# Moving the candidate-gate scan output to another PSUM bank and reordering the VectorE slot program around it

A Trainium2 kernel in raw Bass, reviewed for correctness before it was run.

## The reference

~~~python
import numpy as np
import jax
import jax.numpy as jnp
def _softmax(x, axis=-1):
    return jax.nn.softmax(x, axis=axis)
def _gelu(x):
    return jax.nn.gelu(x, approximate=True)
def _silu(x):
    return jax.nn.silu(x)
def _sigmoid(x):
    return jax.nn.sigmoid(x)
def _layernorm(x, axis=-1, eps=1e-05):
    m = jnp.mean(x, axis=axis, keepdims=True)
    v = jnp.var(x, axis=axis, keepdims=True)
    return (x - m) / jnp.sqrt(v + eps)
def _scatter_add(tgt, idx, src, axis=0):
    return tgt.at[idx].add(src)
def _segment_sum(src, seg, n):
    return jax.ops.segment_sum(src, seg, n)
kernel_name = 'mk_cond_resid_d2_seqx_r4_e79b26'
def setup_inputs(seed: int=0):
    np.random.seed(seed)
    _w = jnp.asarray
    def _rec_inputs():
        import jax
        import jax.numpy as jnp
        _rk = jax.random.key(seed)
        x = -0.0003929 + 0.9999 * jax.random.normal(jax.random.fold_in(_rk, 1), (2, 1024, 256), jnp.float32)
        _lenS = 1024 - jax.random.randint(jax.random.fold_in(_rk, 7), (2,), 0, max(1, 1024 // 4) + 1, jnp.int32)
        _lenS2 = 1024 - jax.random.randint(jax.random.fold_in(_rk, 8), (2,), 0, max(1, 1024 // 4) + 1, jnp.int32)
        cond_1024 = 0.00513981 + 1.0024 * jax.random.normal(jax.random.fold_in(_rk, 11), (2, 256), jnp.float32)
        return (x, cond_1024)
    x, cond_1024 = _rec_inputs()
    def _L0_cond_setup():
        import jax, jax.numpy as jnp
        import numpy as np
        EMBED = 256
        HID = 256
        B, T = (32, 128)
        def _gru_layer(x, Wih, Whh, bih, bhh):
            H = Whh.shape[1]
            xg = jnp.einsum('bti,gi->tbg', x, Wih) + bih
            def step(h, xt):
                hg = h @ Whh.T + bhh
                xr, xz, xn = jnp.split(xt, 3, axis=-1)
                hr, hz, hn = jnp.split(hg, 3, axis=-1)
                r = jax.nn.sigmoid(xr + hr)
                z = jax.nn.sigmoid(xz + hz)
                n = jnp.tanh(xn + r * hn)
                h_new = (1.0 - z) * n + z * h
                return (h_new, h_new)
            h0 = jnp.zeros((x.shape[0], H), dtype=x.dtype)
            _, ys = jax.lax.scan(step, h0, xg)
            return jnp.transpose(ys, (1, 0, 2))
        key = jax.random.key(seed)
        ks = jax.random.split(key, 16)
        s_in = 1.0 / np.sqrt(EMBED)
        s_h = 1.0 / np.sqrt(HID)
        return {'x': jax.random.normal(ks[0], (B, T, EMBED), jnp.float32), 'context': jax.random.normal(ks[1], (B, HID), jnp.float32), 'W_in': jax.random.uniform(ks[2], (HID, EMBED), jnp.float32, -s_in, s_in), 'b_in': jax.random.uniform(ks[3], (HID,), jnp.float32, -s_in, s_in), 'Wih0': jax.random.uniform(ks[4], (3 * HID, HID), jnp.float32, -s_h, s_h), 'Whh0': jax.random.uniform(ks[5], (3 * HID, HID), jnp.float32, -s_h, s_h), 'bih0': jax.random.uniform(ks[6], (3 * HID,), jnp.float32, -s_h, s_h), 'bhh0': jax.random.uniform(ks[7], (3 * HID,), jnp.float32, -s_h, s_h), 'Wih1': jax.random.uniform(ks[8], (3 * HID, HID), jnp.float32, -s_h, s_h), 'Whh1': jax.random.uniform(ks[9], (3 * HID, HID), jnp.float32, -s_h, s_h), 'bih1': jax.random.uniform(ks[10], (3 * HID,), jnp.float32, -s_h, s_h), 'bhh1': jax.random.uniform(ks[11], (3 * HID,), jnp.float32, -s_h, s_h), 'W_out': jax.random.uniform(ks[12], (EMBED, HID), jnp.float32, -s_h, s_h), 'b_out': jax.random.uniform(ks[13], (EMBED,), jnp.float32, -s_h, s_h), 'W_gate': jax.random.uniform(ks[14], (HID, HID), jnp.float32, -s_h, s_h), 'b_gate': jax.random.uniform(ks[15], (HID,), jnp.float32, -s_h, s_h)}
    _L0_cond_all = _L0_cond_setup()
    _L0_cond_in = {k: v for k, v in _L0_cond_all.items() if k in ('W_in', 'b_in', 'Wih0', 'Whh0', 'bih0', 'bhh0', 'Wih1', 'Whh1', 'bih1', 'bhh1', 'W_out', 'b_out', 'W_gate', 'b_gate')}
    del _L0_cond_all
    def _L1_cond_setup():
        import jax, jax.numpy as jnp
        import numpy as np
        D, HS, HE, E, K = (256, 512, 256, 8, 2)
        B, T = (4, 256)
        N_SHARED = 1
        key = jax.random.key(seed)
        ks = jax.random.split(key, 9)
        g = lambda k, shape, s: jax.random.normal(k, shape, jnp.float32) * s
        return {'x': g(ks[0], (B, T, D), 1.0), 't_emb': g(ks[1], (B, D), 1.0), 'router_W': g(ks[2], (2 * D, E), 0.01), 'router_bias': jnp.zeros((E,), jnp.float32), 'w1': g(ks[3], (D, HS), 0.02), 'w3': g(ks[4], (D, HS), 0.02), 'w2': g(ks[5], (HS, D), 0.02), 'W1e': g(ks[6], (E, D, HE), 0.02), 'W2e': g(ks[7], (E, HE, D), 0.02)}
    _L1_cond_all = _L1_cond_setup()
    _L1_cond_in = {k: v for k, v in _L1_cond_all.items() if k in ('router_W', 'router_bias', 'w1', 'w3', 'w2', 'W1e', 'W2e')}
    del _L1_cond_all
    return {'x': x, 'cond_1024': cond_1024, 'L0_cond_W_in': _L0_cond_in['W_in'], 'L0_cond_b_in': _L0_cond_in['b_in'], 'L0_cond_Wih0': _L0_cond_in['Wih0'], 'L0_cond_Whh0': _L0_cond_in['Whh0'], 'L0_cond_bih0': _L0_cond_in['bih0'], 'L0_cond_bhh0': _L0_cond_in['bhh0'], 'L0_cond_Wih1': _L0_cond_in['Wih1'], 'L0_cond_Whh1': _L0_cond_in['Whh1'], 'L0_cond_bih1': _L0_cond_in['bih1'], 'L0_cond_bhh1': _L0_cond_in['bhh1'], 'L0_cond_W_out': _L0_cond_in['W_out'], 'L0_cond_b_out': _L0_cond_in['b_out'], 'L0_cond_W_gate': _L0_cond_in['W_gate'], 'L0_cond_b_gate': _L0_cond_in['b_gate'], 'L1_cond_router_W': _L1_cond_in['router_W'], 'L1_cond_router_bias': _L1_cond_in['router_bias'], 'L1_cond_w1': _L1_cond_in['w1'], 'L1_cond_w3': _L1_cond_in['w3'], 'L1_cond_w2': _L1_cond_in['w2'], 'L1_cond_W1e': _L1_cond_in['W1e'], 'L1_cond_W2e': _L1_cond_in['W2e']}
def reference(x, cond_1024, L0_cond_W_in, L0_cond_b_in, L0_cond_Wih0, L0_cond_Whh0, L0_cond_bih0, L0_cond_bhh0, L0_cond_Wih1, L0_cond_Whh1, L0_cond_bih1, L0_cond_bhh1, L0_cond_W_out, L0_cond_b_out, L0_cond_W_gate, L0_cond_b_gate, L1_cond_router_W, L1_cond_router_bias, L1_cond_w1, L1_cond_w3, L1_cond_w2, L1_cond_W1e, L1_cond_W2e):
    import jax
    import jax.numpy as jnp
    def _L0_cond_ref(x, context, W_in, b_in, Wih0, Whh0, bih0, bhh0, Wih1, Whh1, bih1, bhh1, W_out, b_out, W_gate, b_gate):
        import jax, jax.numpy as jnp
        import numpy as np
        EMBED = 256
        HID = 256
        B, T = (32, 128)
        def _gru_layer(x, Wih, Whh, bih, bhh):
            H = Whh.shape[1]
            xg = jnp.einsum('bti,gi->tbg', x, Wih) + bih
            def step(h, xt):
                hg = h @ Whh.T + bhh
                xr, xz, xn = jnp.split(xt, 3, axis=-1)
                hr, hz, hn = jnp.split(hg, 3, axis=-1)
                r = jax.nn.sigmoid(xr + hr)
                z = jax.nn.sigmoid(xz + hz)
                n = jnp.tanh(xn + r * hn)
                h_new = (1.0 - z) * n + z * h
                return (h_new, h_new)
            h0 = jnp.zeros((x.shape[0], H), dtype=x.dtype)
            _, ys = jax.lax.scan(step, h0, xg)
            return jnp.transpose(ys, (1, 0, 2))
        ctx = context[:, None, :]
        mixed = jnp.tanh(jnp.einsum('bte,he->bth', x, W_in) + b_in + ctx)
        h1 = _gru_layer(mixed, Wih0, Whh0, bih0, bhh0)
        h2 = _gru_layer(h1, Wih1, Whh1, bih1, bhh1)
        gate = jax.nn.sigmoid(jnp.einsum('bh,gh->bg', context, W_gate) + b_gate)
        gated = gate[:, None, :] * h2 + h2
        return jnp.einsum('bth,eh->bte', gated, W_out) + b_out
    def _L1_cond_ref(x, t_emb, router_W, router_bias, w1, w3, w2, W1e, W2e):
        import jax, jax.numpy as jnp
        import numpy as np
        D, HS, HE, E, K = (256, 512, 256, 8, 2)
        B, T = (4, 256)
        N_SHARED = 1
        Bb, Tt, C = x.shape
        xf = x.reshape(-1, C)
        tf = jnp.broadcast_to(t_emb[:, None, :], (Bb, Tt, C)).reshape(-1, C)
        N = xf.shape[0]
        shared = jax.nn.silu(xf @ w1) * (xf @ w3) @ w2
        s = jax.nn.sigmoid((jnp.concatenate([xf, tf], axis=-1) @ router_W).astype(jnp.float32))
        sel_scores = s + router_bias
        _, topk_idx = jax.lax.top_k(sel_scores, K)
        s_sel = jnp.take_along_axis(s, topk_idx, axis=1)
        denom = s_sel.sum(axis=1, keepdims=True)
        gates = jnp.where(denom > 1e-09, s_sel / (denom + 1e-09), 1.0 / K).astype(x.dtype)
        combine = jnp.zeros((N, E), x.dtype).at[jnp.arange(N)[:, None], topk_idx].add(gates)
        h = jax.nn.gelu(jnp.einsum('nc,ech->enh', xf, W1e), approximate=False)
        y = jnp.einsum('enh,ehc->enc', h, W2e)
        routed = jnp.einsum('ne,enc->nc', combine, y)
        return ((shared + routed) / (N_SHARED + K)).reshape(Bb, Tt, C)
    x = x + _L0_cond_ref(x, cond_1024, L0_cond_W_in, L0_cond_b_in, L0_cond_Wih0, L0_cond_Whh0, L0_cond_bih0, L0_cond_bhh0, L0_cond_Wih1, L0_cond_Whh1, L0_cond_bih1, L0_cond_bhh1, L0_cond_W_out, L0_cond_b_out, L0_cond_W_gate, L0_cond_b_gate)
    x = x + _L1_cond_ref(x, cond_1024, L1_cond_router_W, L1_cond_router_bias, L1_cond_w1, L1_cond_w3, L1_cond_w2, L1_cond_W1e, L1_cond_W2e)
    return x
_drawn_inputs = setup_inputs
def setup_inputs(seed=0):
    import zlib
    import numpy as np
    out = dict(_drawn_inputs(seed))
    spreads = {'L1_cond_router_bias': (0.0, 0.587)}
    factors = {'L0_cond_b_in': 8.0,
     'L0_cond_bih0': 3.219,
     'L0_cond_bhh0': 8.0,
     'L0_cond_bhh1': 3.757,
     'L0_cond_W_gate': 3.904,
     'L0_cond_b_gate': 60.505,
     'L1_cond_router_W': 8.0,
     'L1_cond_w1': 7.059,
     'L1_cond_w3': 6.929,
     'L1_cond_w2': 6.919,
     'L1_cond_W1e': 4.468,
     'L1_cond_W2e': 4.341}
    for name, (base, spread) in spreads.items():
        noise = np.random.default_rng([zlib.crc32(name.encode()), seed]).standard_normal(out[name].shape)
        drawn = base * np.exp(spread * noise) if base else spread * noise
        out[name] = jnp.asarray(drawn.astype(out[name].dtype))
    for name, factor in factors.items():
        out[name] = (out[name] * factor).astype(out[name].dtype)
    return out
~~~

## The kernel before

This version passed the check below.

Parts that the change does not touch are left out, as marked.

~~~python
from contextlib import ExitStack
import concourse.bass as bass
from concourse import mybir
from concourse.alu_op_type import AluOpType as ALU
ACT = mybir.ActivationFunctionType
AX = mybir.AxisListType
F32 = mybir.dt.float32
P = 128
B, T, D = 2, 1024, 256
KT = D // P
NQ = 4
U = D // NQ
UB = U // 32
NGATE = 4
CH = 16
ROWS = CH * B
GROUPS = 6 * [8 * CH] + [7 * CH, 5 * CH, 4 * CH]
LAG = CH + 3
SHORT = 56 * CH
ELT = 4
ROW = 2 + UB * ELT
STEP = B * ROW
HS, E, HE = 512, 8, 256
TB = 512
TG = max(GROUPS) * B
SH = HS // P
UNITS = [("s", i) for i in range(SH)] + [("e", i) for i in range(E)]
def places_biases(t):
    return CH <= t < T - CH
def r_first(l, t):
    s = t + LAG * l
    return s % CH not in ((0, 4, 8, 12) if s >= SHORT else (4, 12))
def projection_pieces(l):
    return {4: 0, 12: 1} if l == 0 else {0: 0, 1: 1}
def mixing_pieces():
    free = [s for s in range(1, GROUPS[0]) if s % CH > 2]
    pieces = [(i, q, kt) for i in range(KT, KT * B * T // TB) for q in range(2) for kt in range(KT)]
    return dict(zip(free, pieces))
class Mixture:
    def __init__(self, first, steps, window):
        self.first, self.end, self.steps, self.window = first, first + steps, steps, window
        self.begin = self.end + LAG + 5
        self.sparse = window >= GROUPS[0]
        self.pieces = range(2 if steps > 5 * CH else 1)
        self.y_done = f"y{KT - 1}{self.pieces[-1]}"
        self.ops = {k: [] for k in ("pe", "act", "dve")}
        self.when, self.value, self.engine, self.signals = {}, {}, {}, {}
    def transfer(self, name, after, took):
        self.when[name], self.engine[name], self.value[name] = self.when[after] + took, "spread", 32
        self.signals[name] = after
    def add(self, engine, name, waits, issue, beside=False, even=False):
        last = self.ops[engine][-1][0] if self.ops[engine] else -1
        gap = lambda w: 2 if engine == "pe" and self.engine[w] != "pe" else 0 if engine != "pe" and self.engine[w] == "pe" else 1
        h = max([self.when[w] + gap(w) for w in waits] + [last + (0 if beside else 1)])
        while self.busy(engine, h) or even and self.sparse and h % 2:
            h += 1
        assert h < 2 * self.window, (name, h)
        done_before = [n for n, e in self.engine.items() if e == engine and self.half(n) == h // self.window]
        self.when[name], self.engine[name], self.value[name] = h, engine, len(done_before) + 1
        self.ops[engine].append((h, name, waits, issue))
    def busy(self, engine, h):
        j, part = (h // 2 + self.begin) % CH, h % 2
        if engine == "pe":
            return j in projection_pieces(part ^ 1) or part == 1 and (self.sparse or self.window > 5 * CH and j % 8 != 6)
        if engine == "act":
            return ((j - LAG) if part else j) % CH == 2 or self.sparse and part == 1
        return (j, part) in ((13, 0), (1, 1), (2, 1))
    def half(self, name):
        return self.when[self.signals.get(name, name)] // self.window
    def total(self, engine, half):
        return sum(1 for n, e in self.engine.items() if e == engine and self.half(n) == half)
    def past_half(self, engine, half):
        mine = [o for o in self.ops[engine] if o[0] // self.window == half]
        late = [k for k, o in enumerate(mine) if any(self.half(w) != half for w in o[2])]
        if late or half == 0:
            k = max(late, default=0)
            return half, k + 1, mine[k][0]
        before = [o for o in self.ops[engine] if o[0] // self.window == half - 1]
        return half - 1, len(before), before[-1][0]
    def past_slot(self, half):
        return max(max(self.past_half(k, half)[2] for k in self.ops), half * self.window) // 2
def gru_moe_kernel(nc, a, out):
    with ExitStack() as ctx:
        def sb(name, *shape):
            return ctx.enter_context(nc.sbuf_tensor(name, list(shape), F32))
        def sem(name):
            return ctx.enter_context(nc.semaphore(name))
        w_in = sb("w_in", P, KT, D)
        w_x = [sb(f"w_x{l}", P, KT, NQ, 3 * U) for l in range(2)]
        w_h = [sb(f"w_h{l}", P, KT, NQ, 3 * U) for l in range(2)]
        biases = [sb(f"biases{l}", P, NGATE * U) for l in range(2)]
        w_out = sb("w_out", P, KT, D)
        w_gate = sb("w_gate", P, KT, D)
        w_r = sb("w_r", P, 2 * KT, E)
        w_1 = sb("w_1", P, KT, HS)
        w_3 = sb("w_3", P, KT, HS)
        w_2 = sb("w_2", P, SH, D)
        w_1e = sb("w_1e", P, E, KT, HE)
        w_2e = sb("w_2e", P, E, KT, D)
        b_in = sb("b_in", P, KT)
        b_out = sb("b_out", P, KT)
        b_gate = sb("b_gate", P, KT)
        b_r = sb("b_r", E, 1)
        cond = sb("cond", P, KT, B)
        ones = sb("ones", P, ROWS)
        x_t = sb("x_t", P, KT, T * B)
        mixed = sb("mixed", P, KT, T * B + ROWS)
        hist = sb("hist", P, KT, ROWS + T * B)
        w_b = [hist[:, 0, l * NQ * NGATE * U:(l + 1) * NQ * NGATE * U].rearrange("p (q u) -> p q u", q=NQ) for l in range(2)]
        in_bias = sb("in_bias", P, KT, B)
        gate_th = sb("gate_th", P, KT, B)
        gate1 = sb("gate1", P, KT, B)
        b_gate_half = sb("b_gate_half", P, KT)
        r_bias = sb("r_bias", E, B)
        stage = [sb(f"stage{l}", P, KT, ROWS) for l in range(2)]
        cells = [sb(f"cells{l}", P, CH * STEP) for l in range(2)]
        factors = [sb(f"factors{l}", P, STEP) for l in range(2)]
        r_pre = [sb(f"r_pre{l}", P, ROWS, UB) for l in range(2)]
        z_pre = [sb(f"z_pre{l}", P, ROWS, UB) for l in range(2)]
        n_second = [[sb(f"n_second{l}_{p}", P, ROWS, UB, 3) for p in range(2)] for l in range(2)]
        x2 = sb("x2", P, KT, TG)
        y = sb("y", P, KT, TG)
        NB = TG // 32
        score_th = sb("score_th", E, TG)
        scores = sb("scores", 32, 2, TG)
        by_tok = sb("by_tok", 32, 2, NB, 32)
        order = sb("order", 32, E)
        top = sb("top", 32, NB)
        rest = sb("rest", 32, NB, E)
        equal = sb("equal", 32, NB, E)
        lead = sb("lead", 32, NB)
        mask = sb("mask", 32, NB, E)
        sel = sb("sel", 32, NB, E)
        denom = sb("denom", 32, NB)
        big = sb("big", 32, NB)
        recip = sb("recip", 32, NB)
        tie = sb("tie", 32, NB)
        comb = sb("comb", 32, NB, 32)
        comb_t = sb("comb_t", P, TG)
        c_all = sb("c_all", P, E, TG)
        act_t = [sb(f"act_t{i}", P, KT, TG) for i in range(2)]
        mid = sb("mid", P, 2, TG)
        hid = [sb(f"hid{i}", P, KT, TG) for i in range(2)]
        weights = nc.dram_tensor("weights", (E, TG), F32, kind="Internal").ap()
        banks = [ctx.enter_context(nc.psum_tensor(f"bank{i}", [P, 512], F32)) for i in range(8)]
        r_sums = [[banks[l][:, p * U:(p + 1) * U] for p in range(2)] for l in range(2)]
        sums = [[banks[2 + l][:, p * NGATE * U:(p + 1) * NGATE * U] for p in range(2)] for l in range(2)]
        acc = banks[4][:, :].rearrange("p (m n) -> p m n", m=KT)
        ups = [banks[5 + i][:, :].rearrange("p (m n) -> p m n", n=TG) for i in range(2)]
        n_scan = [banks[l][:, 2 * U:2 * U + 3 * B * UB] for l in range(2)]
        n_first = [banks[7][:, 3 * ROWS * UB * l:3 * ROWS * UB * (l + 1)].rearrange("p (r b e) -> p r b e", b=UB, e=3) for l in range(2)]
        s_ld = sem("s_ld")
        s_xld = [sem(f"s_xld{i}") for i in range(B * T // TB)]
        s_bld = sem("s_bld")
        s_wld = [sem(f"s_wld{l}") for l in range(2)]
        s_mld = sem("s_mld")
        s_set = sem("s_set")
        s_bias = sem("s_bias")
        s_zero = sem("s_zero")
        s_mps = sem("s_mps")
        s_cps = sem("s_cps")
        s_mix = sem("s_mix")
        s_gate = sem("s_gate")
        s_stg = sem("s_stg")
        s_bps = sem("s_bps")
        s_bsb = sem("s_bsb")
        s_x0 = sem("s_x0")
        s_hist = sem("s_hist")
        KINDS = ("r", "pe", "turn", "for_n", "n", "for_h", "h", "pool", "bias", "x", "xn", "go")
        sets = [[{k: sem(f"s_{k}{l}_{p}") for k in KINDS} for p in range(2)] for l in range(2)]
        m_sets = [{k: sem(f"m_{k}_{p}") for k in ("pe", "dve", "act", "spread", "out", "go")} for p in range(2)]
        def numbers(semaphores):
            nums = [s.num for s in semaphores.values()]
            assert nums == list(range(nums[0], nums[0] + len(nums)))
            return range(nums[0], nums[0] + len(nums))
        first_loads = [(w_in, "w_in"), (b_in, "b_in"), (cond, "cond"), (w_gate, "w_gate"), (b_gate, "b_gate"), (w_r, "w_r")]
        gru_loads = [[(w_x[l], f"w_x{l}"), (w_h[l], f"w_h{l}")] for l in range(2)]
        late_loads = [(w_out, "w_out"), (w_1, "w_1"), (w_3, "w_3"), (w_2, "w_2"), (w_1e, "w_1e"), (w_2e, "w_2e"),
                      (b_out, "b_out"), (b_r, "b_r")]
        NTB = B * T // TB
        def load_x(sp, nb):
            sp.dma_start(x_t[:, :, nb * TB:(nb + 1) * TB], a["x_t"][:, :, nb * TB:(nb + 1) * TB]).then_inc(s_xld[nb], 16)
        def own_rows(j):
            return slice(B * j, B * j + B)
        def cell_part(ap, e):
            return ap.rearrange("p (r x) -> p r x", x=ROW)[:, :, 2 + e::ELT]
        def step_rows(l, j):
            return cells[l][:, j * STEP:(j + 1) * STEP]
        def step_cells(l, j, first=2):
            return cells[l][:, j * STEP + first:(j + 1) * STEP - 2 + first]
        def held(l):
            return cell_part(cells[l][:], 1).rearrange("p r k -> p k r")
        def state_tile(l, j, kt):
            return held(l)[:, kt, 0:B * (j + 1)]
        def schedule(s0, n):
            for s in range(s0, s0 + n):
                yield s, (s if s < T else None), (s - LAG if 0 <= s - LAG < T else None)
        def by_columns(pe, ps, w, x, start, stop):
            for g in range(NQ):
                strip = slice(32 * g, 32 * g + 32)
                mm = pe.matmul(ps[strip], w[:, strip], x, start=start, stop=stop, tile_position=(0, 32 * g),
                               skip_group_check=True)
            return mm
        def feature_tile(w, m):
            return w[:, m * P:(m + 1) * P]
        def mix_input(pe, i, q, kt):
            nb, m = divmod(i, KT)
            if q == kt == 0:
                if m == 0:
                    pe.wait_ge(s_xld[nb], 16)
                if i >= 3:
                    pe.wait_ge(s_mix, B * (i - 2))
            at = TB // 2 * q
            mm = by_columns(pe, banks[4 + i % 3][:, at:at + TB // 2], feature_tile(w_in[:, kt], m),
                            x_t[:, kt, nb * TB + at:nb * TB + at + TB // 2], q == kt == 0, kt == KT - 1)
            if q == 1 and kt == KT - 1:
                mm.then_inc(s_mps, 1)
        def place_biases(pe, l):
            for p in range(2):
                for g in range(NQ):
                    strip = slice(32 * g, 32 * g + 32)
                    pe.matmul(sums[l][p][strip], ones[:, :], w_b[l][:, g, :], start=p == 0, stop=False,
                              tile_position=(0, 32 * g), skip_group_check=True)
                    mm = pe.matmul(r_sums[l][p][strip], ones[:, :], w_b[l][:, g, 2 * U:3 * U], start=p == 0, stop=False,
                                   tile_position=(0, 32 * g), skip_group_check=True)
            mm.then_inc(s_bps, 1)
        def project_all(pe, l, p, kt):
            for g in range(NQ):
                mm = pe.matmul(sums[l][p][32 * g:32 * g + 32, U:], stage[l][:, kt, :], w_x[l][:, kt, g, :],
                               start=False, stop=False, tile_position=(0, 32 * g), skip_group_check=True)
            return mm
        def recur(pe, l, t):
            p, j = t // CH % 2, t % CH
            s = sets[l][p]
            if j:
                pe.wait_ge(s["h"], j)
            elif t >= CH:
                pe.wait_ge(sets[l][1 - p]["h"], CH)
            if j == 0:
                pe.wait_ge(sets[l][1 - p]["xn"], 1)
            if j == CH - 1 and (l == 0 or t < T - 1):
                pe.wait_ge(s["go"], 1)
            if r_first(l, t):
                for kt in range(KT):
                    for g in range(NQ):
                        mm = pe.matmul(r_sums[l][p][32 * g:32 * g + B * (j + 1)], state_tile(l, j, kt), w_h[l][:, kt, g, 2 * U:],
                                       start=False, stop=False, tile_position=(0, 32 * g), skip_group_check=True)
                mm.then_inc(s["r"], 1)
            if j == 3 and places_biases(t):
                pe.wait_ge(s["bias"], 1)
            width = 2 * U if r_first(l, t) else 3 * U
            for kt in range(KT):
                for g in range(NQ):
                    mm = pe.matmul(sums[l][p][32 * g:32 * g + B * (j + 1), 0:width], state_tile(l, j, kt), w_h[l][:, kt, g, 0:width],
                                   start=False, stop=False, tile_position=(0, 32 * g), skip_group_check=True)
            mm.then_inc(s["pe"], 1)
        def project_at(pe, l, s, staged):
            kt = projection_pieces(l)[s % CH]
            p = s // CH % 2
            t = s if l == 0 else s - 1 - LAG
            if kt == 0:
                pe.wait_ge(sets[0][p]["pool"], staged)
                if l == 1 and s // CH == 1:
                    pe.wait_ge(s_wld[1], 16 * len(gru_loads[1]))
                if t >= CH:
                    pe.wait_ge(sets[l][p]["bias"], 1)
            if t >= 0:
                pe.wait_ge(sets[l][p]["turn"], 2 * (t % CH) + 2)
            mm = project_all(pe, l, 1 - p, kt)
            if kt == KT - 1:
                mm.then_inc(sets[l][p]["x"], 1)
        def pe_slots(pe, s0, n, base):
            for s, t0, t1 in schedule(s0, n):
                j = s % CH
                if t0 is not None:
                    recur(pe, 0, t0)
                if s in MIXING:
                    mix_input(pe, *MIXING[s])
                if j in projection_pieces(1) and CH <= s < T + CH:
                    project_at(pe, 1, s, 1)
                mixture_at(pe, "pe", s, 0, base)
                if t1 is not None:
                    recur(pe, 1, t1)
                if j in projection_pieces(0) and s < T - CH:
                    project_at(pe, 0, s, 2)
                mixture_at(pe, "pe", s, 1, base)
        def blocks(ap):
            return ap.rearrange("p (b i) -> p b i", i=32)
        def take_r(v, l, p):
            v.tensor_copy(r_sums[l][p], sums[l][p][:, 2 * U:3 * U])
        def take_n(v, l, p):
            v.transpose(n_second[l][p][:, :, :, 2].rearrange("p i b -> p b i"),
                        blocks(sums[l][p][:, 3 * U:])).then_inc(sets[l][1 - p]["xn"], 1)
        def dve_turn_r(v, l, t):
            p, j = t // CH % 2, t % CH
            s = sets[l][p]
            if r_first(l, t):
                v.wait_ge(s["r"], sum(r_first(l, i) for i in range(t - j, t + 1)))
                at = r_sums[l][p]
            else:
                v.wait_ge(s["pe"], j + 1)
                at = sums[l][p][:, 2 * U:3 * U]
            if j == CH - 1 and t < T - 1:
                v.wait_ge(s["go"], 1)
            v.transpose(r_pre[l][:].rearrange("p i b -> p b i"), blocks(at)).then_inc(s["turn"], 1)
        def dve_turn_nz(v, l, t):
            p, j = t // CH % 2, t % CH
            s = sets[l][p]
            v.wait_ge(s["pe"], j + 1)
            if j == 0:
                v.wait_ge(sets[l][1 - p]["xn"], 1)
            v.transpose(n_first[l][:, :, :, 2].rearrange("p i b -> p b i"), blocks(sums[l][p][:, 0:U])).then_inc(s["for_n"], 1)
            v.transpose(z_pre[l][:].rearrange("p i b -> p b i"), blocks(sums[l][p][:, U:2 * U])).then_inc(s["turn"], 1)
        def dve_n(v, l, t):
            p, j = t // CH % 2, t % CH
            s = sets[l][p]
            own = own_rows(j)
            v.wait_ge(s["for_n"], 2 * (j + 1))
            v.tensor_tensor_scan(n_scan[l], n_first[l][:, own].rearrange("p i b e -> p (i b e)"),
                                 n_second[l][p][:, own].rearrange("p i b e -> p (i b e)"), 0.0, ALU.mult, ALU.add)\
                .then_inc(s["n"], 1)
        def dve_h(v, l, t):
            p, j = t // CH % 2, t % CH
            s = sets[l][p]
            v.wait_ge(s["for_h"], 2 * (j + 1))
            if j == CH // 2:
                v.wait_ge(s["pool"], 1)
            v.tensor_tensor_scan(step_cells(l, (j + 1) % CH, 0), factors[l][:, 2:], step_cells(l, j), 0.0, ALU.mult, ALU.add)\
                .then_inc(s["h"], 1)
        def dve_slots(v, s0, n, base):
            for s, t0, t1 in schedule(s0, n):
                c, j = divmod(s, CH)
                p = c % 2
                if t0 is not None and r_first(0, t0):
                    dve_turn_r(v, 0, t0)
                if 0 <= s - 1 - LAG < T:
                    dve_h(v, 1, s - 1 - LAG)
                if t0 is not None and not r_first(0, t0):
                    dve_turn_r(v, 0, t0)
                if t0 is not None:
                    dve_turn_nz(v, 0, t0)
                    if j == 13 and t0 < T - CH:
                        v.wait_ge(sets[0][p]["x"], 1)
                        take_r(v, 0, 1 - p)
                    dve_n(v, 0, t0)
                    if j == 13 and t0 < T - CH:
                        take_n(v, 0, 1 - p)
                mixture_at(v, "dve", s, 0, base)
                if t0 is not None:
                    dve_h(v, 0, t0)
                if t1 is not None:
                    dve_turn_r(v, 1, t1)
                    dve_turn_nz(v, 1, t1)
                if CH <= s < T + CH and j == 1:
                    v.wait_ge(sets[1][p]["x"], 1)
                    take_r(v, 1, 1 - p)
                if t1 is not None:
                    dve_n(v, 1, t1)
                if CH <= s < T + CH and j == 2:
                    take_n(v, 1, 1 - p)
                mixture_at(v, "dve", s, 1, base)
        def act_r(act, l, t):
            p, j = t // CH % 2, t % CH
            s = sets[l][p]
            own = own_rows(j)
            act.wait_ge(s["turn"], 2 * j + 1)
            if j == CH - 1 and t < T - 1:
                act.wait_ge(s["go"], 1)
            act.activation(n_second[l][p][:, own, :, 0], r_pre[l][:, own], ACT.Tanh, scale=0.5).then_inc(s["for_n"], 1)
        def act_zn(act, l, t):
            p, j = t // CH % 2, t % CH
            s = sets[l][p]
            act.wait_ge(s["turn"], 2 * j + 2)
            act.activation(cell_part(factors[l][:], 2), z_pre[l][:, own_rows(j)], ACT.Tanh, scale=0.5)
            act.wait_ge(s["n"], j + 1)
            n = n_scan[l].rearrange("p (i b e) -> p i b e", i=B, e=3)[:, :, :, 2:]
            to = step_rows(l, j).rearrange("p (i x) -> p i x", x=ROW)[:, :, 2:].rearrange("p i (b e) -> p i b e", e=ELT)[:, :, :, 0::2]
            act.activation(to, n.to_broadcast([P, B, UB, 2]), ACT.Tanh).then_inc(s["for_h"], 1)
            if j == 2 and places_biases(t):
                act.activation(sums[l][1 - p], biases[l][:], ACT.Identity).then_inc(s["bias"], 1)
        def mixed_tanh(act, i, b):
            nb, m = divmod(i, KT)
            if b == 0:
                act.wait_ge(s_mps, i + 1)
            act.activation(mixed[:, m, nb * TB + b:(nb + 1) * TB:B], banks[4 + i % 3][:, b::B], ACT.Tanh,
                           bias=in_bias[:, m, b:b + 1]).then_inc(s_mix, 1)
        def act_slots(act, s0, n, base):
            for s, t0, t1 in schedule(s0, n):
                done = MIXING[s - 1][0] if s - 1 in MIXING and MIXING[s - 1][1:] == (1, KT - 1) else None
                if t0 is not None:
                    act_r(act, 0, t0)
                if t0 is not None:
                    act_zn(act, 0, t0)
                if done is not None:
                    mixed_tanh(act, done, 0)
                mixture_at(act, "act", s, 0, base)
                if t1 is not None:
                    act_r(act, 1, t1)
                    act_zn(act, 1, t1)
                if done is not None:
                    mixed_tanh(act, done, 1)
                mixture_at(act, "act", s, 1, base)
        def pool_await(pool, l, t):
            p, j = t // CH % 2, t % CH
            if j:
                pool.wait_ge(sets[l][p]["h"], j)
            elif t:
                pool.wait_ge(sets[l][1 - p]["go"], 1)
                pool.wait_ge(sets[l][1 - p]["h"], CH)
        def pool_half(pool, l, t):
            p, j = t // CH % 2, t % CH
            pool.tensor_scalar(cell_part(step_rows(l, j), 3), cell_part(step_rows(l, j), 1), 0.5, None, ALU.mult)\
                .then_inc(sets[l][p]["for_h"], 1)
        HALF = ROWS // 2
        def copy_first(pool, to, l):
            pool.tensor_copy(to[:, :, 0:HALF], held(l)[:, :, B:HALF + B])
        def copy_second(pool, to, l, done):
            pool.tensor_copy(to[:, :, HALF:ROWS - B], held(l)[:, :, HALF + B:])
            pool.tensor_copy(to[:, :, ROWS - B:], held(l)[:, :, 0:B]).then_inc(done, 1)
        def gate_history(pool, mix, piece, done):
            kt, b = divmod(piece, B)
            rows = hist[:, kt, ROWS + mix.first * B + b:ROWS + mix.end * B:B]
            gated = pool.tensor_scalar(rows, rows, gate1[:, kt, b:b + 1], None, ALU.mult)
            if piece == KT * B - 1:
                gated.then_inc(done, 1)
        def pool_slots(pool, s0, n, base):
            for s, t0, t1 in schedule(s0, n):
                c, j = divmod(s, CH)
                p = c % 2
                if s <= T and j == 0:
                    pool_await(pool, 0, s)
                    copy_second(pool, stage[1][:], 0, sets[0][p]["pool"])
                if t0 is not None:
                    if j:
                        pool_await(pool, 0, t0)
                    pool_half(pool, 0, t0)
                    if j == CH // 2:
                        copy_first(pool, stage[1][:], 0)
                    if j == 0:
                        if c % (TB // ROWS) == TB // ROWS - 1 and c < T // CH - 1:
                            pool.wait_ge(s_mix, B * KT * ((c + 1) * ROWS // TB + 1))
                        pool.tensor_copy(stage[0][:], mixed[:, :, bass.ds(base + (c + 1) * ROWS, ROWS)])\
                            .then_inc(sets[0][p]["pool"], 1)
                if t1 is not None:
                    pool_await(pool, 1, t1)
                    pool_half(pool, 1, t1)
                    if t1 % CH == CH // 2:
                        at = (t1 + CH // 2) * B
                        copy_first(pool, hist[:, :, at:at + ROWS], 1)
                    if t1 % CH == 0:
                        now = sets[1][t1 // CH % 2]["pool"]
                        copy_second(pool, hist[:, :, t1 * B:t1 * B + ROWS], 1, now)
                    for mix in mixtures:
                        if 0 <= t1 - mix.end < KT * B:
                            done = sets[1][mix.end // CH % 2]["pool"]
                            if t1 == mix.end:
                                pool.wait_ge(done, 1)
                            gate_history(pool, mix, t1 - mix.end, done)
                if s == T + LAG:
                    pool.wait_ge(sets[1][1]["h"], CH)
                    copy_second(pool, hist[:, :, T * B:T * B + ROWS], 1, s_hist)
                    pool.wait_ge(s_hist, 1)
                    for piece in range(KT * B):
                        gate_history(pool, mixtures[-1], piece, s_hist)
        def sp_slots(sp, s0, n, base):
            for s, t0, t1 in schedule(s0, n):
                for l, t in ((0, t0), (1, t1)):
                    if t is not None and t % CH == 0:
                        p = t // CH % 2
                        now = sets[l][p]
# ... lines 471 to 477 left out
                mix = in_window(s)
                if mix is None:
                    continue
                m, n = s - mix.begin, mix.steps * B
# ... lines 482 to 507 left out
        def wait_for(eng, mix, name):
            eng.wait_ge(m_sets[mix.half(name)][mix.engine[name]], mix.value[name])
        def mixture_at(eng, engine, s, part, base):
            mix = in_window(s)
            if mix is None:
                return
            h = (s - mix.begin) * 2 + part
            for at, name, waits, issue in mix.ops[engine]:
                if at != h:
# ... lines 517 to 519 left out
                half = h // mix.window
                if name == "out00" and mix is mixtures[0]:
                    eng.wait_ge(s_mld, 16 * len(late_loads))
                    eng.wait_ge(s_mix, B * NTB * KT)
                if name == "out00" and mix is not mixtures[0]:
                    eng.wait_ge(m_sets[1]["dve"], before(mix).value[before(mix).y_done])
                if name == "out00":
                    eng.wait_ge(sets[1][mix.end // CH % 2]["pool"] if mix is not mixtures[-1] else s_hist, 2)
                if mix.value[name] == mix.total(engine, half) and not (mix is mixtures[-1] and half == 1):
                    eng.wait_ge(m_sets[half]["go"], 1)
                issue(eng, mix.first * B).then_inc(m_sets[half][engine], 1)
# ... lines 531 to 534 left out
        TILES = dict(x2=x2, y=y, mid=mid, score_th=score_th, scores=scores, comb_t=comb_t, c_all=c_all)
        BLOCKS = dict(by_tok=by_tok, top=top, rest=rest, equal=equal, lead=lead, mask=mask, sel=sel, denom=denom, big=big,
# ... lines 537 to 542 left out
        def plan(mix, x2, y, mid, score_th, scores, comb_t, c_all, by_tok, top, rest, equal, lead, mask, sel, denom, big, recip,
                 tie, comb, acc, ups, act_t, hid):
            TG = mix.steps * B
            TH, NB = TG // len(mix.pieces), TG // 32
            LAST = mix.pieces[-1]
            def tokens(q):
                return slice(TH * q, TH * q + TH)
            for m in range(KT):
                for kt in range(KT):
                    mix.add("pe", f"out{m}{kt}", (), lambda pe, col, m=m, kt=kt: by_columns(
                        pe, ups[0][:, m], feature_tile(w_out[:, kt], m), hist[:, kt, bass.ds(col + ROWS, TG)], m == kt == 0, kt == KT - 1))
            for m in range(KT):
                for q in mix.pieces:
# ... lines 556 to 574 left out
            def nonlinear(u):
                kind, i = UNITS[u]
                bank, done = ups[u % 2], f"up{u}_{1}{KT - 1}"
                read = () if u < 2 or kind == "e" and mix is mixtures[-1] else (last_hid(u - 2),)
                if kind == "s":
                    mix.add("act", f"act{u}", (done,) + read, lambda act, col: act.activation(
# ... lines 581 to 592 left out
            def acted(u, m):
                if mix is not mixtures[-1]:
                    return act_t[u % 2][:, m]
                return mixed[:, m, TG * (u - SH):TG * (u - SH + 1)]
# ... lines 597 to 628 left out
            ROUTE = [
                ("s", "score1", lambda v, col: v.tensor_scalar(scores[0:E, 0], score_th[:], 0.5, 0.5, ALU.mult, ALU.add)),
                ("s_bias", "s", lambda v, col: v.tensor_scalar(scores[0:E, 1], scores[0:E, 0], b_r[:, 0:1], None, ALU.add)),
                ("tok0", "s", lambda v, col: v.transpose(flat(by_tok[:, 0]), scores[:, 0])),
                ("tok1", "s_bias", lambda v, col: v.transpose(flat(by_tok[:, 1]), scores[:, 1])),
# ... lines 634 to 638 left out
                ("denom", "sel", lambda v, col: v.tensor_reduce(denom[:], sel[:], AX.X, ALU.add)),
                ("big", "denom", lambda v, col: v.tensor_scalar(big[:], denom[:], 1e-9, None, ALU.is_gt)),
                ("dplus", "denom", lambda v, col: v.tensor_scalar(denom[:], denom[:], 1e-9, None, ALU.add)),
                ("recip", "dplus", lambda v, col: v.reciprocal(recip[:], denom[:])),
                ("tie", "big", lambda v, col: v.tensor_scalar(tie[:], big[:], -0.5, 0.5, ALU.mult, ALU.add)),
# ... lines 644 to 664 left out
            mix.transfer("spread", "comb_t", 12)
            if mix is mixtures[-1]:
                for u in range(SH, len(UNITS)):
                    up(u)
# ... lines 669 to 690 left out
        MIXING = mixing_pieces()
        END = mixtures[-1].begin + mixtures[-1].window
# ... lines 693 to 695 left out
        NSET = 9
# ... lines 697 to 715 left out
        def _(pe):
            pe.wait_ge(s_ld, 16 * len(first_loads))
            for m in range(KT):
                for kt in range(KT):
                    pe.matmul(banks[0][:, B * m:B * m + B], feature_tile(w_gate[:, kt], m), cond[:, kt, :],
                              start=(kt == 0), stop=(kt == KT - 1))
            for kt in range(KT):
                mm = pe.matmul(banks[1][0:E, 0:B], w_r[:, KT + kt, :], cond[:, kt, :], start=(kt == 0), stop=(kt == KT - 1))
            mm.then_inc(s_cps, 1)
            for i in range(KT):
# ... lines 726 to 740 left out
        def _(v):
# ... lines 742 to 754 left out
            v.wait_ge(s_ld, 16 * len(first_loads))
            v.tensor_scalar(b_gate_half[:], b_gate[:], 0.5, None, ALU.mult)
            for b in range(B):
                last = v.tensor_tensor(in_bias[:, :, b], b_in[:], cond[:, :, b], ALU.add)
# ... lines 759 to 776 left out
        def _(act):
            act.wait_ge(s_bias, 1)
            act.wait_ge(s_cps, 1)
            for m in range(KT):
                act.activation(gate_th[:, m, :], banks[0][:, B * m:B * m + B], ACT.Tanh, bias=b_gate_half[:, m:m + 1], scale=0.5)\
                   .then_inc(s_gate, 1)
            act.activation(r_bias[:], banks[1][0:E, 0:B], ACT.Identity, scale=0.5).then_inc(s_gate, 1)
            for i in range(KT):
                for b in range(B):
# ... lines 786 to 789 left out
        def _(pool):
# ... lines 791 to 793 left out
            pool.wait_ge(s_mix, B * KT)
            pool.tensor_copy(stage[0][:], mixed[:, :, 0:ROWS]).then_inc(s_stg, 1)
            pool.wait_ge(s_bias, 2)
            pool.wait_ge(s_x0, 1)
# ... lines 798 to 803 left out
def _state_rows(w):
    return w.reshape((NQ, UB, 32) + w.shape[1:]).swapaxes(1, 2).reshape((P, KT) + w.shape[1:])
def _rows(w):
    return w.reshape((-1, P) + w.shape[1:]).swapaxes(0, 1)
def kernel(**inputs):
# ... lines 809 to 812 left out
    R, Z, N = 0, 1, 2
# ... lines 814 to 825 left out
    for l in range(2):
        rows = _state_rows if l else _rows
        arrays[f"w_x{l}"] = rows(_gate_columns(i[f"L0_cond_Wih{l}"], (Z, R, N)))
        arrays[f"w_h{l}"] = _state_rows(_gate_columns(i[f"L0_cond_Whh{l}"], (N, Z, R)))
        arrays[f"b_x{l}"] = _gate_columns(i[f"L0_cond_bih{l}"], (Z, R, N))[None]
        arrays[f"b_h{l}"] = _gate_columns(i[f"L0_cond_bhh{l}"], (N, Z, R))[None]
    arrays = {k: np.ascontiguousarray(v) for k, v in arrays.items()}
    nc = bacc.Bacc("TRN2", target_bir_lowering=False, num_devices=1)
    a = {k: nc.dram_tensor(f"in_{k}", v.shape, F32, kind="ExternalInput").ap() for k, v in arrays.items()}
    out = nc.dram_tensor("out_y", (P, KT, T * B), F32, kind="ExternalOutput").ap()
# ... lines 836 to 840 left out
~~~

## The change

The scan that forms each step's candidate pre-activation is on the recurrence's critical path, but in one slot per chunk it waited behind the copy of the next chunk's r projections, because both used the same PSUM bank. The change gives `n_scan` its own columns in bank 7, beside `n_first`, so `dve_n` can issue right after `dve_turn_nz` while the copy runs under ScalarE's tanh. For layer 0 it also moves `take_n` from slot 13 to slot 14, so the two extra VectorE jobs fall in different slots. The mixture planner keeps the new slot free in the long windows.

~~~diff
--- before.py
+++ after.py
@@ -63,9 +63,9 @@
         if engine == "pe":
             return j in projection_pieces(part ^ 1) or part == 1 and (self.sparse or self.window > 5 * CH and j % 8 != 6)
         if engine == "act":
             return ((j - LAG) if part else j) % CH == 2 or self.sparse and part == 1
-        return (j, part) in ((13, 0), (1, 1), (2, 1))
+        return (j, part) in ((13, 0), (1, 1), (2, 1)) or self.sparse and (j, part) == (14, 0)
     def half(self, name):
         return self.when[self.signals.get(name, name)] // self.window
     def total(self, engine, half):
         return sum(1 for n, e in self.engine.items() if e == engine and self.half(n) == half)
@@ -146,9 +146,10 @@
         r_sums = [[banks[l][:, p * U:(p + 1) * U] for p in range(2)] for l in range(2)]
         sums = [[banks[2 + l][:, p * NGATE * U:(p + 1) * NGATE * U] for p in range(2)] for l in range(2)]
         acc = banks[4][:, :].rearrange("p (m n) -> p m n", m=KT)
         ups = [banks[5 + i][:, :].rearrange("p (m n) -> p m n", n=TG) for i in range(2)]
-        n_scan = [banks[l][:, 2 * U:2 * U + 3 * B * UB] for l in range(2)]
+        SCAN = 2 * 3 * ROWS * UB
+        n_scan = [banks[7][:, SCAN + 3 * B * UB * l:SCAN + 3 * B * UB * (l + 1)] for l in range(2)]
         n_first = [banks[7][:, 3 * ROWS * UB * l:3 * ROWS * UB * (l + 1)].rearrange("p (r b e) -> p r b e", b=UB, e=3) for l in range(2)]
         s_ld = sem("s_ld")
         s_xld = [sem(f"s_xld{i}") for i in range(B * T // TB)]
         s_bld = sem("s_bld")
@@ -338,25 +339,25 @@
                 if t0 is not None and not r_first(0, t0):
                     dve_turn_r(v, 0, t0)
                 if t0 is not None:
                     dve_turn_nz(v, 0, t0)
+                    dve_n(v, 0, t0)
                     if j == 13 and t0 < T - CH:
                         v.wait_ge(sets[0][p]["x"], 1)
                         take_r(v, 0, 1 - p)
-                    dve_n(v, 0, t0)
-                    if j == 13 and t0 < T - CH:
+                    if j == 14 and t0 < T - CH:
                         take_n(v, 0, 1 - p)
                 mixture_at(v, "dve", s, 0, base)
                 if t0 is not None:
                     dve_h(v, 0, t0)
                 if t1 is not None:
                     dve_turn_r(v, 1, t1)
                     dve_turn_nz(v, 1, t1)
+                if t1 is not None:
+                    dve_n(v, 1, t1)
                 if CH <= s < T + CH and j == 1:
                     v.wait_ge(sets[1][p]["x"], 1)
                     take_r(v, 1, 1 - p)
-                if t1 is not None:
-                    dve_n(v, 1, t1)
                 if CH <= s < T + CH and j == 2:
                     take_n(v, 1, 1 - p)
                 mixture_at(v, "dve", s, 1, base)
         def act_r(act, l, t):
~~~

## The check

The check is the build for the chip, then a run in the instruction-level simulator with its race detector on. The run must end, and the outputs must be finite and agree with the reference within bounds. The ways it can end:

A. it passes
B. a data race: two accesses to the same memory (SBUF, PSUM or DRAM) that nothing orders, a PSUM bank conflict among them
C. a semaphore race: a wait that different increments can meet, or an increment or clear that is not ordered with a wait and can change what the wait sees
D. deadlock or hang: instructions wait on each other for ever, whether the build finds the cycle, the simulator stops, or the run times out
E. NaN or inf turns up in an output or on the way
F. wrong values: finite, but they differ from the reference by more than the check allows
G. a read of memory that was never written or still holds another tile's data, or an access out of bounds
H. the build refuses the kernel: no space, an operand or instruction that the hardware rules do not allow, or a check of the builder such as low-precision accumulation
I. the chip stops the program with an error

## The review, before the run

**Space in bank 7.** `n_first` takes 2 × 3·32·2 = 384 columns. `SCAN` is 384, so `n_scan[0]` is 384:396 and `n_scan[1]` is 396:408, within 512 and disjoint. The scan writes all 12 columns before ScalarE reads element 2 of each triple, so there is no unwritten read. It still has one PSUM input (`n_first`) and one SBUF input (`n_second`).

**Bank 7 conflicts, the main new risk.** Both layers' scan outputs now share a bank that VectorE also writes in `dve_turn_nz`. The Trainium skill's PSUM page says different engines collide per bank and quadrant even at disjoint columns, so every ScalarE read must be ordered against both layers' VectorE work.
- Layer 0: ScalarE reads `n_scan[0]` after `act.wait_ge(s["n"], j + 1)`. VectorE then does only `take_r` or `take_n` (banks 0 and 2), a mixture op (`acc` and `ups`, banks 4 to 6) and `dve_h(v, 0, t0)`. That last one waits on `for_h` ≥ 2(j+1).
- Each step gives `for_h` one increment from ScalarE and one from Pool. Pool cannot run a step ahead, since `pool_await` needs `h`. So the wait proves the read is over before layer 1's `dve_turn_nz` writes bank 7.
- Layer 1: before the next bank 7 access come `take_r`/`take_n` (banks 1 and 3), a mixture op, possibly `dve_turn_r(v, 0, t0)` (bank 0), and `dve_h(v, 1, s - 1 - LAG)`, which waits likewise. It precedes layer 0's `dve_turn_nz`.
- At s = 19 layer 1 starts and its `dve_h` first appears at s = 20. After s = 1023 only layer 1 remains. Both edges hold.
- No PE code shown writes bank 7.

**`take_r` after `dve_n`.** It touches banks 0/2 or 1/3. PE's matmuls for this step are done, because `dve_turn_nz` waited on `pe` ≥ j+1. PE's next access to those banks is the next `recur`, which waits on `h` (layer 1's first, at t = 0, on the `xn` of `take_n` instead), and `dve_h` and `take_n` follow `take_r` on VectorE. ScalarE writes these banks only in the bias placement at step j = 2, which falls at slots 2 and 5. With `n_scan` gone from banks 0 and 1, ScalarE's tanh read no longer meets the copy there.

**The `x` wait.** Layer 0's `x` is raised at the end of PE slot 12 and waited on in slot 13. Layer 1's is raised in slot 1 before `recur(pe, 1, t1)`. Neither increment needs a later VectorE instruction, so moving the wait past `dve_n` makes no cycle.

**`take_n` at slot 14.** VectorE already saw `x` in slot 13. Nothing rewrites `sums[0][1-p]` in between: `recur` works on `sums[0][p]`, and layer 0 projections run only at 4 and 12. PE's step 15 waits for the `h` raised after `take_n`. The `xn` increment still comes before PE and VectorE wait for it at j = 0, once per chunk. The guard `t0 < T - CH` gives the same answer at 13 and 14 for every chunk. `n_second[0][1-p]` was last read in the previous chunk, and next-chunk ScalarE writes go to element 0 after a later `turn`.

**Numerics.** Operands and arithmetic order are unchanged.

**Least trusted: the planner.** Blocking (14, 0) cuts VectorE's half-slots in a 128-slot window from 232 to 224. It can push mixture ops later, or across the half boundary at h = 128. Values, totals and `past_half` are recomputed from the schedule, and dependencies are explicit waits, so the shift should be absorbed. Two exposures remain: `assert h < 2 * self.window`, and an op that is both the last of its half and late, which would wait for a `go` that depends on it. PE is the crowded engine, with 112 usable half-slots, and its slack is not visible. Shorter windows keep their old schedule, where a mixture op may follow `take_n` in slot 14 harmlessly.

Chances: A 79%, B 6%, C 3%, D 4%, E 1%, F 2%, G 1%, H 3%, I 1%.

Forecast: A

## The result

The version passed the check. It also gave the right result on a Trainium2 chip.

## An earlier try

An earlier version of this change failed with a data race:

~~~text
PsumBankConflict: PSUM bank conflict (core 0): Activation READ(bank0) and the earlier DVE WRITE(bank0) both use PSUM bank 0, partitions 0-31, and nothing orders them: the earlier instruction is DVE instruction #110 and engine Activation is only synchronized with DVE instructions through #109. Two engines may not access one 2048-byte PSUM bank within the same 32-partition quadrant at the same time, reads included and whether or not their bytes overlap (here partitions 0-127 on DVE and 0-127 on Activation): the bank is one single-ported RAM per partition and the hardware does not arbitrate. On trn2 the NEFF runs to completion and NRT reports TRAINIUM_NC_ERROR_TYPE_PSUM_COLLISION (NRT_EXEC_COMPLETED_WITH_ERR, code 1004), a colliding read can return corrupted data and a colliding Activation or DVE write is mostly dropped; measured for every pairing of a PE write, an Activation read or write and a DVE read or write in one block, clean across quadrants and across banks. Order the two with a semaphore wait, or put them on different banks. (neuron-cc's scheduler fences such pairs, in a pass concourse does not run; Tile serializes the accesses to each PSUM bank.)
[cut]
~~~

From that version to this one:

~~~diff
--- before.py
+++ after.py
@@ -141,19 +141,20 @@
         act_t = [sb(f"act_t{i}", P, KT, TG) for i in range(2)]
         mid = sb("mid", P, 2, TG)
         hid = [sb(f"hid{i}", P, KT, TG) for i in range(2)]
         weights = nc.dram_tensor("weights", (E, TG), F32, kind="Internal").ap()
         banks = [ctx.enter_context(nc.psum_tensor(f"bank{i}", [P, 512], F32)) for i in range(8)]
         r_sums = [[banks[l][:, p * U:(p + 1) * U] for p in range(2)] for l in range(2)]
         sums = [[banks[2 + l][:, p * NGATE * U:(p + 1) * NGATE * U] for p in range(2)] for l in range(2)]
         acc = banks[4][:, :].rearrange("p (m n) -> p m n", m=KT)
         ups = [banks[5 + i][:, :].rearrange("p (m n) -> p m n", n=TG) for i in range(2)]
-        n_scan = [banks[l][:, 2 * U:2 * U + 3 * B * UB] for l in range(2)]
+        SCAN = 2 * 3 * ROWS * UB
+        n_scan = [banks[7][:, SCAN + 3 * B * UB * l:SCAN + 3 * B * UB * (l + 1)] for l in range(2)]
         n_first = [banks[7][:, 3 * ROWS * UB * l:3 * ROWS * UB * (l + 1)].rearrange("p (r b e) -> p r b e", b=UB, e=3) for l in range(2)]
         s_ld = sem("s_ld")
         s_xld = [sem(f"s_xld{i}") for i in range(B * T // TB)]
         s_bld = sem("s_bld")
         s_wld = [sem(f"s_wld{l}") for l in range(2)]
         s_mld = sem("s_mld")
         s_set = sem("s_set")
         s_bias = sem("s_bias")
         s_zero = sem("s_zero")
~~~

## Which parts matter

Each of these was run through the same check:

- the change without its part at lines 67 to 67 (from `return (j, part) in ((13, 0), (1, 1), (2, 1))`) of the kernel before: passed the check
- the change without its part at lines 150 to 150 (from `n_scan = [banks[l][:, 2 * U:2 * U + 3 * B * UB] for l in range(2)]`) of the kernel before: failed with a data race ("PsumBankConflict: PSUM bank conflict (core 0): Activation READ(bank0) and the earlier DVE WRITE(bank0) both use PSUM bank 0, partitions 0-31, and nothing orders them: the earlier instruction is DVE instruction #110 and engine Activation is only synchronized with DVE instructions through #109. Two engines may not access one 2048-byte PSUM bank within the same 32-partition quadrant at the same time, reads included and whether or not their bytes overlap (here partitions 0-127 on DVE and 0-127 on Activation): the bank is one single-ported RAM per partition a")
- the change without its part at lines 342 to 342 (from `if j == 13 and t0 < T - CH:`) of the kernel before: deadlocked ("DeadlockException: Deadlock detected! / simulate(): machine quiescent with 76 timeline(s) still parked — deadlock: /   core 0 I-1233: parked on DeviceAcquire { device: Engine { engine: PE, component: WAIT_STAGE }, role: OTHER, parts: DeviceParts { mask: 65535, mode: 0 } }")

## Why

The place that decides the result is `n_scan`. The earlier try differed from this version only in its `n_scan` line, so it is the same program as the run without the part at line 150, and both gave the same conflict report.

**Why the bank had to change.** The old `n_scan[0]` and `r_sums[0]` both lay in bank 0. In the kernel before, slot 13 issued `take_r(v, 0, 1 - p)` and then `dve_n(v, 0, t0)`. ScalarE's `act.wait_ge(s["n"], j + 1)` therefore also covered the copy ahead of the scan.

With the scan first, the wait is met while the copy is still to come. The report says this: the read is synchronized with VectorE through #109, and the bank 0 write is #110. In the slot code shown, `take_r` is the VectorE write to bank 0 that now follows the scan before `dve_h`. This match rests on the code, because the lines left out prevent counting to #110. Different columns would not help, since the report and the Trainium skill's PSUM page both treat a bank and quadrant as the unit.

**Why bank 7 is safe.** `n_first` fills columns 0:384. `n_scan` takes 384:396 and 396:408, below 512. Setting `SCAN` to 192 would have laid `n_scan[0]` over `n_first[1]`, which is scan input (not run).

VectorE already wrote this bank for both layers, and ScalarE now reads it too, so ScalarE's read for one layer must end before VectorE touches bank 7 for the other. `dve_h` gives that order with `v.wait_ge(s["for_h"], 2 * (j + 1))`. ScalarE and Pool each add one per step. Pool cannot run ahead, since `pool_await` needs `h`, so the count proves that the tanh read has finished.
- `dve_h(v, 0, t0)` stands before layer 1's `dve_turn_nz`.
- `dve_h(v, 1, s - 1 - LAG)` stands before layer 0's `dve_turn_nz`.

Putting either `dve_h` behind the other layer's `dve_turn_nz` would leave that bank 7 write unordered with the tanh read (not run).

**The moved copy and transpose.** `take_r` waits for `x`, which PE raises in slot 12 for layer 0 and in slot 1, ahead of `recur(pe, 1, t1)`, for layer 1. In layer 0, `take_n` in slot 14 reads `sums[0][1 - p]` in bank 2. PE has finished step 14, because `dve_turn_nz` waited for `pe`. PE's next use of bank 2 waits for the `h` of the `dve_h` that follows `take_n`. The `xn` increment still comes before the waits at step 0 of the next chunk.

**The run without the part at line 342.** That part is the inserted `dve_n(v, 0, t0)`. The old call stays deleted, so layer 0's scan is issued nowhere. In slot order, ScalarE's `act_zn` at the first step waits for `n`, and the only increment was in the missing scan. VectorE then waits in `dve_h` for ScalarE's share of `for_h`, and PE's next `recur` waits for `h`. The report does show PE parked. This run proves that the call is needed. It says nothing about its place.

**The reservation of (14, 0).** The version without it passed, so this check does not need it. The planner rebuilds its values and totals either way.

**Not settled.** No run isolates the slot 14 move or the layer 1 reorder. The reported conflict names bank 0 only; the like conflict in bank 1 follows from the code. No timing is shown, so any gain in speed is open.

## On a chip

This version also gave the right result on a Trainium2 chip, so a wrong value there is not an open question for the run made. The Trainium skill's PSUM page says that the hardware neither arbitrates nor stalls on a bank collision, so the order through `for_h` has to hold at every timing; that order rests on the code. Whether the reorder shortens the step on a chip rests on nothing shown.

## The review in hindsight

The forecast was right. Two steps decided it. The first was to treat the shared bank 7 as the main new risk and to walk VectorE's order for both layers up to the next `dve_h`, with the `for_h` count of 2(j+1) worked out for ScalarE and Pool.

The second was the remark that "With `n_scan` gone from banks 0 and 1, ScalarE's tanh read no longer meets the copy there." This is the very conflict that the earlier try reported. The review gave it one sentence as a consequence. It did not say that the reorder depends on it, or that the old order was safe because the copy preceded the scan.

The least trust went to the planner's new reserved half-slot. The counts given there are correct, but the run without that part passed too, so the pass does not depend on it.

## What to carry to other kernels

When an instruction is moved ahead of another on the same engine, look for waits elsewhere that covered both because of the old order. After the move, the consumer's wait no longer covers the one now behind, and if that one and the consumer touch the same PSUM bank and quadrant with nothing else ordering them, they can collide even at disjoint columns. Moving a buffer to another bank removes one conflict and creates new neighbours, so trace every user of the new bank to the wait that separates it. When a run with one part left out fails, check first whether that part held the only remaining call of something.
